# Expert-unit pipeline in the overlapped rounds: rounds and order of the gate, up and down parts

A Trainium2 kernel in raw Bass, reviewed for correctness before it was run.

## The reference

~~~python
import numpy as np
import jax
import jax.numpy as jnp
def _softmax(x, axis=-1):
    return jax.nn.softmax(x, axis=axis)
def _gelu(x):
    return jax.nn.gelu(x, approximate=True)
def _silu(x):
    return jax.nn.silu(x)
def _sigmoid(x):
    return jax.nn.sigmoid(x)
def _layernorm(x, axis=-1, eps=1e-05):
    m = jnp.mean(x, axis=axis, keepdims=True)
    v = jnp.var(x, axis=axis, keepdims=True)
    return (x - m) / jnp.sqrt(v + eps)
def _scatter_add(tgt, idx, src, axis=0):
    return tgt.at[idx].add(src)
def _segment_sum(src, seg, n):
    return jax.ops.segment_sum(src, seg, n)
kernel_name = 'mk_sandwich_d1_jaxref_r8_2fe901'
def setup_inputs(seed: int=0):
    np.random.seed(seed)
    _w = jnp.asarray
    def _L0_attn_setup():
        import jax, jax.numpy as jnp
        import numpy as np
        DIM = 128
        HEADS = 16
        HEAD_DIM = DIM // HEADS
        THRESH = 0.29514
        SHARP = 15.0
        LN_EPS = 1e-05
        NORM_EPS = 1e-12
        def _l2norm(t):
            n = jnp.sqrt(jnp.sum(t * t, axis=-1, keepdims=True))
            return t / jnp.maximum(n, NORM_EPS)
        key = jax.random.key(seed)
        ks = jax.random.split(key, 8)
        s = 1.0 / np.sqrt(DIM)
        sg = 1.0 / np.sqrt(HEAD_DIM)
        return {'x': jax.random.normal(ks[0], (2, 256, DIM), dtype=jnp.float32), 'Wq': jax.random.uniform(ks[1], (DIM, DIM), jnp.float32, -s, s), 'Wk': jax.random.uniform(ks[2], (DIM, DIM), jnp.float32, -s, s), 'Wv': jax.random.uniform(ks[3], (DIM, DIM), jnp.float32, -s, s), 'gq': jax.random.uniform(ks[4], (HEAD_DIM,), jnp.float32, -sg, sg), 'gk': jax.random.uniform(ks[5], (HEAD_DIM,), jnp.float32, -sg, sg), 'Wo': jax.random.uniform(ks[6], (DIM, DIM), jnp.float32, -s, s), 'bo': jax.random.uniform(ks[7], (DIM,), jnp.float32, -s, s), 'ln_w': jnp.ones((DIM,), jnp.float32), 'ln_b': jnp.zeros((DIM,), jnp.float32)}
    _L0_attn_in = _L0_attn_setup()
    def _L0_ffn_setup():
        import jax, jax.numpy as jnp
        import numpy as np
        B, S, D, F, E, K = (4, 256, 128, 512, 8, 2)
        FS = 128
        LN_EPS = 1e-05
        def _swiglu(x, gu_w, dn_w):
            gate, up = jnp.split(x @ gu_w, 2, axis=-1)
            gate = jnp.clip(gate, -10.0, 10.0)
            return jax.nn.silu(gate) * up @ dn_w
        key = jax.random.key(seed)
        ks = jax.random.split(key, 6)
        s = 0.02
        return {'x': jax.random.normal(ks[0], (B, S, D), jnp.float32), 'ln_gamma': jnp.ones((D,), jnp.float32), 'ln_beta': jnp.zeros((D,), jnp.float32), 'router_w': jax.random.normal(ks[1], (D, E), jnp.float32) * s, 'gate_up_w': jax.random.normal(ks[2], (E, D, 2 * F), jnp.float32) * s, 'down_w': jax.random.normal(ks[3], (E, F, D), jnp.float32) * s, 'shared_gate_up_w': jax.random.normal(ks[4], (D, 2 * FS), jnp.float32) * s, 'shared_down_w': jax.random.normal(ks[5], (FS, D), jnp.float32) * s}
    _L0_ffn_in = _L0_ffn_setup()
    _d = {'L0_attn_x': _L0_attn_in['x'], 'L0_attn_Wq': _L0_attn_in['Wq'], 'L0_attn_Wk': _L0_attn_in['Wk'], 'L0_attn_Wv': _L0_attn_in['Wv'], 'L0_attn_gq': _L0_attn_in['gq'], 'L0_attn_gk': _L0_attn_in['gk'], 'L0_attn_Wo': _L0_attn_in['Wo'], 'L0_attn_bo': _L0_attn_in['bo'], 'L0_attn_ln_w': _L0_attn_in['ln_w'], 'L0_attn_ln_b': _L0_attn_in['ln_b'], 'L0_ffn_ln_gamma': _L0_ffn_in['ln_gamma'], 'L0_ffn_ln_beta': _L0_ffn_in['ln_beta'], 'L0_ffn_router_w': _L0_ffn_in['router_w'], 'L0_ffn_gate_up_w': _L0_ffn_in['gate_up_w'], 'L0_ffn_down_w': _L0_ffn_in['down_w'], 'L0_ffn_shared_gate_up_w': _L0_ffn_in['shared_gate_up_w'], 'L0_ffn_shared_down_w': _L0_ffn_in['shared_down_w']}
    _x0 = _d['L0_attn_x']
    _d['L0_attn_x'] = jax.random.normal(jax.random.fold_in(jax.random.key(seed), 1), (1, 2048, 128), dtype=_x0.dtype)
    del _x0
    return _d
def reference(L0_attn_x, L0_attn_Wq, L0_attn_Wk, L0_attn_Wv, L0_attn_gq, L0_attn_gk, L0_attn_Wo, L0_attn_bo, L0_attn_ln_w, L0_attn_ln_b, L0_ffn_ln_gamma, L0_ffn_ln_beta, L0_ffn_router_w, L0_ffn_gate_up_w, L0_ffn_down_w, L0_ffn_shared_gate_up_w, L0_ffn_shared_down_w):
    def _L0_attn_ref(x, Wq, Wk, Wv, gq, gk, Wo, bo, ln_w, ln_b):
        import jax, jax.numpy as jnp
        import numpy as np
        DIM = 128
        HEADS = 16
        HEAD_DIM = DIM // HEADS
        THRESH = 0.29514
        SHARP = 15.0
        LN_EPS = 1e-05
        NORM_EPS = 1e-12
        def _l2norm(t):
            n = jnp.sqrt(jnp.sum(t * t, axis=-1, keepdims=True))
            return t / jnp.maximum(n, NORM_EPS)
        B, T, D = x.shape
        mu = jnp.mean(x, axis=-1, keepdims=True)
        var = jnp.mean((x - mu) ** 2, axis=-1, keepdims=True)
        x_norm = (x - mu) / jnp.sqrt(var + LN_EPS) * ln_w + ln_b
        def split_heads(t):
            return t.reshape(B, T, HEADS, HEAD_DIM).transpose(0, 2, 1, 3)
        q = _l2norm(split_heads(x_norm @ Wq))
        k = _l2norm(split_heads(x_norm @ Wk))
        v = split_heads(x @ Wv)
        align = jnp.einsum('bhtd,bhsd->bhts', q, k)
        resonance = jax.nn.sigmoid((align - THRESH) * SHARP)
        gate_q = jnp.einsum('bhtd,d->bht', q, gq)
        gate_k = jnp.einsum('bhsd,d->bhs', k, gk)
        modulation = resonance * gate_q[..., :, None] * gate_k[..., None, :]
        collapse = jnp.einsum('bhts,bhsd->bhtd', modulation, v)
        collapse = collapse.transpose(0, 2, 1, 3).reshape(B, T, D)
        return collapse @ Wo + bo
    def _L0_ffn_ref(x, ln_gamma, ln_beta, router_w, gate_up_w, down_w, shared_gate_up_w, shared_down_w):
        import jax, jax.numpy as jnp
        import numpy as np
        B, S, D, F, E, K = (4, 256, 128, 512, 8, 2)
        FS = 128
        LN_EPS = 1e-05
        def _swiglu(x, gu_w, dn_w):
            gate, up = jnp.split(x @ gu_w, 2, axis=-1)
            gate = jnp.clip(gate, -10.0, 10.0)
            return jax.nn.silu(gate) * up @ dn_w
        b, s, d = x.shape
        xf = x.reshape(-1, d)
        mu = jnp.mean(xf, axis=-1, keepdims=True)
        var = jnp.var(xf, axis=-1, keepdims=True)
        xn = (xf - mu) * jax.lax.rsqrt(var + LN_EPS) * ln_gamma + ln_beta
        logits = xn @ router_w
        probs = jax.nn.softmax(logits, axis=-1)
        topv, topi = jax.lax.top_k(probs, K)
        topv = topv / jnp.sum(topv, axis=-1, keepdims=True)
        comb = jnp.sum(jax.nn.one_hot(topi, E, dtype=xn.dtype) * topv[..., None], axis=1)
        out = jnp.zeros_like(xf)
        for e in range(E):
            out = out + comb[:, e:e + 1] * _swiglu(xn, gate_up_w[e], down_w[e])
        out = out + _swiglu(xn, shared_gate_up_w, shared_down_w)
        return out.reshape(b, s, d)
    x = L0_attn_x
    x = x + _layernorm(_L0_attn_ref(_layernorm(x, axis=-1), L0_attn_Wq, L0_attn_Wk, L0_attn_Wv, L0_attn_gq, L0_attn_gk, L0_attn_Wo, L0_attn_bo, L0_attn_ln_w, L0_attn_ln_b), axis=-1)
    x = x + _layernorm(_L0_ffn_ref(_layernorm(x, axis=-1), L0_ffn_ln_gamma, L0_ffn_ln_beta, L0_ffn_router_w, L0_ffn_gate_up_w, L0_ffn_down_w, L0_ffn_shared_gate_up_w, L0_ffn_shared_down_w), axis=-1)
    return x
_drawn_inputs = setup_inputs
def setup_inputs(seed=0):
    import zlib
    import numpy as np
    out = dict(_drawn_inputs(seed))
    spreads = {'L0_attn_ln_w': (1.0, 0.2),
     'L0_attn_ln_b': (0.0, 0.1),
     'L0_ffn_ln_gamma': (1.0, 0.2),
     'L0_ffn_ln_beta': (0.0, 0.1)}
    factors = {}
    for name, (base, spread) in spreads.items():
        noise = np.random.default_rng([zlib.crc32(name.encode()), seed]).standard_normal(out[name].shape)
        drawn = base * np.exp(spread * noise) if base else spread * noise
        out[name] = jnp.asarray(drawn.astype(out[name].dtype))
    for name, factor in factors.items():
        out[name] = (out[name] * factor).astype(out[name].dtype)
    return out
~~~

## The kernel before

This version passed the check below.

Parts that the change does not touch are left out, as marked.

~~~python
from contextlib import ExitStack
import concourse.bass as bass
from concourse import mybir
P = 128
T = 2048
D = 128
H = 16
HD = D // H
SLOTS = 4
G = 4
NG = H // G
TB = 512
SUB = TB // P
NB = T // TB
ST = T // P
E = 8
F = 512
FC = F // P
NT = 15
NU = NT + 1
WE = 2 * F + FC * D
GS, DS = 3, 5
ROUNDS = NG * ST
LAG = 3
THRESH, SHARP, EPS, NORM_EPS = 0.29514, 15.0, 1e-5, 1e-12
QK_SCALE = 64.0
RSQRT_MAGIC = 1597463007.0
F32 = mybir.dt.float32
F32R = mybir.dt.float32r
F16 = mybir.dt.float16
BF16 = mybir.dt.bfloat16
I32 = mybir.dt.int32
U32 = mybir.dt.uint32
ALU = mybir.AluOpType
ACT = mybir.ActivationFunctionType
AX_X = mybir.AxisListType.X
LOW_SLOT, HIGH_AGAIN, LOW_AGAIN = (1, 2), (2, 1), (3, 3)
C_ID, C_MA, C_MB, C_IO = 0, P, 2 * P, 3 * P
C_FULL, C_UPTO, C_TILE = C_IO + E, C_IO + E + SUB, C_IO + E + SUB + E * E
V_LNW, V_LNB, V_GAM, V_BET, V_GQ, V_GK, V_BO = 0, 1, 2, 3, 4, 5, 5 + HD
V_GROW, V_BROW = V_BO + D, V_BO + 2 * D
NCONST, NVEC = C_TILE + NT, 5 + HD + 3 * D
K_IDENT, K_UNDER, K_ONES = 0, P, 2 * P
S_X, S_W, S_D, S_HI, S_LO, S_SIG, S_PROD, S_OUT, S_GAM, S_BET, S_RX = range(11)
X_TOP, HID_BITS = 14, 22
OUT_ROUND, TURN_ROUND, ROUTE_ROUND, RANK_ROUND, SHARED_ROUND, FINISH_ROUND = 1, 8, 10, 12, 13, 16
FIRST_UNIT, LAST_UNIT = 22, 59
PROJECT_ROUND = 63
MAX_ROUND, BOUND_ROUND, SCALE_ROUND, SPLIT_ROUND = 17, 26, 29, 33
PROLOGUE = [("tokens", 0), ("project", 0), ("tokens", 1), ("square", 0), ("project", 1), ("high", 0),
            ("square", 1), ("turn", 0), ("tokens", 2), ("rounds", 1), ("high", 1), ("project", 2),
            ("square", 2), ("turn", 1), ("tokens", 3), ("rounds", 1), ("high", 2), ("project", 3), ("rounds", 1),
            ("square", 3), ("turn", 2), ("rounds", 2), ("high", 3), ("rounds", 3), ("turn", 3)]
WIDE_FROM, WIDE_TO = 9, 60
def score_pair(n):
    return (n - 2 * WIDE_FROM) % 3 if 2 * WIDE_FROM <= n < 2 * WIDE_TO else n % 2
def scores_before(n):
    return max([m + 1 for m in range(n) if score_pair(m) == score_pair(n)], default=0)
def unit_round(u, part):
    if u == 0:
        return (SHARED_ROUND, FIRST_UNIT - 1, SHARED_ROUND + 1)[part]
    return FIRST_UNIT + (3 * (u - 1) + part) * (LAST_UNIT + 1 - FIRST_UNIT) // (3 * NT)
def build(nc, x, wqkv, vecs, consts, ident16, wo, router, gu, down, out):
    ctx = ExitStack()
    with ctx:
        def sb(name, shape, dt=F32):
            return ctx.enter_context(nc.sbuf_tensor(name, shape, dt))
        def sem(name):
            return ctx.enter_context(nc.semaphore(name))
        const_sb = sb("const_sb", [P, NCONST])
        vec_sb = sb("vec_sb", [P, NVEC])
        id16 = sb("id16", [P, 3 * P], F16)
        wo_sb = sb("wo_sb", [P, NG, D])
        rw_sb = sb("rw_sb", [P, E])
        hid_hi = sb("hid_hi", [P, LAG, TB], F16)
        hid_lo = sb("hid_lo", [P, LAG, TB], F16)
        vg = sb("vg", [P, ST, H, HD])
        qT = sb("qT", [P, NG, TB], F16)
        coll = sb("coll", [P, NG, TB])
        gate_q = sb("gate_q", [P, TB])
        gq_parts = sb("gq_parts", [P, 8])
        gq16 = sb("gq16", [P, 3], BF16)
        gm_a = sb("gm_a", [P, P], BF16)
        gm_b = sb("gm_b", [P, P], BF16)
        gm_t = sb("gm_t", [P, P])
        sig_bias = sb("sig_bias", [P, 1])
        tok = sb("tok", [P, SUB, D])
        xn_hi = sb("xn_hi", [P, TB], F16)
        xn_lo = sb("xn_lo", [P, TB], F16)
        xrow = sb("xrow", [P, SUB, 2 * D], F16)
        xT = sb("xT", [P, 3, 2 * P], F16)
        gu_ring = sb("gu_ring", [P, GS, 4 * F], F16)
        dn_ring = sb("dn_ring", [P, DS, 2 * FC * D], F16)
        gu_shared = sb("gu_shared", [P, 4 * P], F16)
        dn_shared = sb("dn_shared", [P, 2 * D], F16)
        y_tok = sb("y_tok", [P, 2, SUB, D])
        wmax = sb("wmax", [P, 2, E + 1])
        bound = sb("bound", [P, 3])
        bounds = sb("bounds", [P, P * 3])
        scl = sb("scl", [P, 11])
        pw = sb("pw", [P, 2, 3])
        grow = sb("grow", [P, 2, D])
        rws = sb("rws", [P, E])
        bst = sb("bst", [P, ST - SUB, 6])
        mv = sb("mv", [P, ST, 2])
        small = sb("small", [P, 3, SUB])
        var12 = sb("var12", [P, 2, ST])
        fac12 = sb("fac12", [P, 2, ST])
        fac_t = sb("fac_t", [P, 2, ST])
        fac2 = sb("fac2", [P, ST])
        logit = sb("logit", [P, SUB, E])
        top = sb("top", [P, SUB, 8])
        topi = sb("topi", [P, SUB, 8], U32)
        topf = sb("topf", [P, SUB, 2])
        pause = sb("pause", [P, 1])
        tdiff = sb("tdiff", [P, SUB])
        twt = sb("twt", [P, 2, 2, SUB])
        hot = sb("hot", [P, 2, SUB, E])
        mask = sb("mask", [P, SUB, E], F16)
        full = sb("full", [P, E, SUB])
        tiles = sb("tiles", [P, E])
        upto = sb("upto", [P, E, E])
        ends = sb("ends", [P, E])
        starts = sb("starts", [P, E])
        place = sb("place", [P, SUB, E])
        picked = sb("picked", [P, 2, SUB, E])
        slotf = sb("slotf", [P, 2 * SUB])
        slot = sb("slot", [P, 2, 2 * SUB], U32)
        over = sb("over", [P, NT, E])
        tilef = sb("tilef", [P, NT])
        tile_e = sb("tile_e", [P, NT], I32)
        work = sb("work", [P, E * WE + 3 * P])
        gate_c = [work[:, n * TB:(n + 1) * TB] for n in (0, 1)]
        prod = [work[:, n * TB:(n + 1) * TB] for n in (2, 3)]
        sg = [work[:, n * TB:(n + 1) * TB] for n in (4, 5)]
        hid = [work[:, n * TB:(n + 1) * TB] for n in (6, 7)]
        x1 = [work[:, n * TB:(n + 1) * TB].rearrange("p (s d) -> p s d", s=SUB) for n in (8, 9)]
        acc, result, xa = [work[:, n * TB:(n + 1) * TB].rearrange("p (s d) -> p s d", s=SUB) for n in (10, 11, 12)]
        xnT = work[:, 13 * TB:14 * TB]
        y_out = work[:, 14 * TB:14 * TB + NT * D].rearrange("p (n d) -> p n d", d=D)
        xg = work[:, 18 * TB:18 * TB + NT * D].bitcast(F16).rearrange("p (n d) -> p n d", d=2 * D)
        def gu_in(e):
            return work[:, e * WE:e * WE + (2 * F if e < E else 2 * P)]
        def down_in(e):
            return work[:, e * WE + 2 * F:(e + 1) * WE] if e < E else work[:, e * WE + 2 * P:e * WE + 3 * P]
        kT = sb("kT", [P, NG, T], F16)
        res = sb("res", [P, 2, G, TB])
        NQK = 2 * SUB * H
        with ExitStack() as pro_ctx:
            def scratch(name, shape, dt=F32):
                return pro_ctx.enter_context(nc.sbuf_tensor(name, shape, dt))
            x_sb = scratch("x_sb", [P, ST, D])
            w_qkv = scratch("w_qkv", [P, 3 * D])
            lnb_all = scratch("lnb_all", [P, P])
            b_qk = scratch("b_qk", [P, 2 * D])
            ssq = scratch("ssq", [P, NQK])
            rn = scratch("rn", [P, NQK])
            rn_t = scratch("rn_t", [P, NQK])
            gk_prod = scratch("gk_prod", [P, SUB * H, HD])
            gk_s = scratch("gk_s", [P, SUB * H])
            pwork = scratch("pwork", [P, 12 * TB])
        hT = pwork[:, 0:TB]
        raw = [m.rearrange("p (s n) -> p s n", s=SUB)
               for m in (pwork[:, TB:4 * TB], coll[:, 0:3, :].rearrange("p g t -> p (g t)"))]
        q_out = y_tok[:].rearrange("p n s d -> p (n s d)").bitcast(F16).rearrange("p (g t) -> p g t", g=NG)
        qk = pwork[:, 4 * TB:6 * TB].rearrange("p (w n) -> p w n", w=2)
        sq = pwork[:, 6 * TB:8 * TB].rearrange("p (n d) -> p n d", d=HD)
        split = pwork[:, 8 * TB:12 * TB].bitcast(F16).rearrange(
            "p (w n s d) -> p w n s d", w=2, s=SLOTS, d=HD)
        q_dram = nc.dram_tensor("q_dram", (NB, P, NG, TB), F16).ap()
        gu_dram = nc.dram_tensor("gu_dram", (E, P, 4 * F), F16).ap()
        dn_dram = nc.dram_tensor("dn_dram", (E, P, 2 * FC * D), F16).ap()
        bound_dram = nc.dram_tensor("bound_dram", (P * 3,), F32).ap()
        xs_dram = nc.dram_tensor("xs_dram", (NT * P, 2 * D), F16).ap()
        ys_dram = nc.dram_tensor("ys_dram", (NT * P, D), F32).ap()
        S = ctx.enter_context(nc.psum_tensor("S", [P, G, TB], F32))
        AV = ctx.enter_context(nc.psum_tensor("AV", [P, TB], F32))
        GB = ctx.enter_context(nc.psum_tensor("GB", [P, TB], F32))
        UO = ctx.enter_context(nc.psum_tensor("UO", [P, 2, TB], F32))
        UB, OB = UO[:, 0, :], UO[:, 1, :]
# ... lines 181 to 537 left out
        def _(pe):
# ... lines 539 to 627 left out
                for j in range(SUB):
                    mm = nc.tensor.transpose(UB[:, j * P:(j + 1) * P], tok[:, j, :], ident)
                mm.then_inc(n2_mm, 1)
            def route(i):
                pe.wait_ge(xn_ready, i * 3)
                for j in range(SUB):
                    mm = nc.tensor.matmul(OB[:, j * E:(j + 1) * E], xnT[:, j * P:(j + 1) * P], rws[:], start=True, stop=True)
                mm.then_inc(router_mm, 1)
            def rank(i):
                pe.wait_ge(mask_ready, i)
                under, ones = id16[:, K_UNDER:K_UNDER + P], id16[:, K_ONES:K_ONES + P]
                for j in range(SUB):
                    for m in range(j + 1):
                        nc.tensor.matmul(OB[:, j * E:(j + 1) * E], under if m == j else ones, mask[:, m, :], start=m == 0, stop=m == j)
                for m in range(SUB):
                    mm = nc.tensor.matmul(OB[:, SUB * E:(SUB + 1) * E], ones, mask[:, m, :], start=m == 0, stop=m == SUB - 1)
                mm.then_inc(rank_mm, 1)
            def turn_tile(i, t):
                pe.wait_ge(tiles_in[tile_group(t)], i * 16)
                if t >= 2 and late(i):
                    pe.wait_ge(tile_turned, (i - 1) * NT + t - 1)
                elif t >= 2:
                    pe.wait_ge(tile_turned, (i - 1) * NT + t)
                    pe.wait_ge(y_ready, (i - 1) * NU + max(t - 1 - LAG, 0))
                for w in (0, 1):
                    mm = nc.tensor.transpose(tile_bank(i, t)[:, w * P:(w + 1) * P], xg[:, t, w * P:(w + 1) * P], id16[:, K_IDENT:K_IDENT + P])
                mm.then_inc(tile_mm, 1)
            def three_passes(bank, w_hi, w_lo, v_hi, v_lo, first=True, last=True):
                for n, (w, v) in enumerate(((w_hi, v_hi), (w_hi, v_lo), (w_lo, v_hi))):
                    mm = nc.tensor.matmul(bank, w, v, start=first and n == 0, stop=last and n == 2)
                return mm
            def expand(bank, u, m, w):
                if u == 0:
                    g = gu_shared[:].rearrange("p (h w n) -> p h w n", h=2, w=2)
                    return three_passes(bank, g[:, 0, w, :], g[:, 1, w, :], xn_hi[:], xn_lo[:])
                g = gu_ring[:, m % GS, :].rearrange("p (h w n) -> p h w n", h=2, w=2)
                v = xT[:, (u - 1) % 3, :]
                for c in range(FC):
                    f = slice(c * P, (c + 1) * P)
                    mm = three_passes(bank[:, f], g[:, 0, w, f], g[:, 1, w, f], v[:, 0:P], v[:, P:2 * P])
                return mm
            def gate_up(i, u, part, gate_reader):
                n, m = (i - 1) * NU + u, (i - 1) * NT + u - 1
                if part == 0:
                    if late(i) and u > 0:
                        gate_reader = (gate_clipped, n - 1)
                    pe.wait_ge(*gate_reader)
                    if u == 0:
                        pe.wait_ge(xn_ready, i * 3)
                        pe.wait_ge(weights_split, E + 1)
                    else:
                        pe.wait_ge(tile_turned, m + 1)
                        pe.wait_ge(gu_loaded[m % GS], (m // GS + 1) * 16)
                    expand(gate_bank(i, u), u, m, 0).then_inc(gate_mm, 1)
                    return gate_clipped, n + 1
                if part == 1:
                    if u >= LAG:
                        hidden_out(i, u - LAG)
                    for t in turned_with(u):
                        turn_tile(i, t)
                    return gate_reader
                if u > 0:
                    pe.wait_ge(prod_ready, n - 1 if late(i) else n)
                if u == (4 if late(i) else 3):
                    pe.wait_ge(y_ready, (i - 1) * NU + 1)
                expand(up_bank(i, u), u, m, 1).then_inc(up_mm, 1)
                return gate_reader
            def hidden_out(i, u):
                n, m = (i - 1) * NU + u, (i - 1) * NT + u - 1
                pe.wait_ge(hid_split, n + 1)
                if u == 0:
                    pe.wait_ge(prod_ready, n + LAG)
                    for j in range(SUB):
                        t = slice(j * P, (j + 1) * P)
                        mm = three_passes(UB[:, j * D:(j + 1) * D], hid_hi[:, u % LAG, t], hid_lo[:, u % LAG, t],
                                          dn_shared[:, 0:D], dn_shared[:, D:2 * D])
                    mm.then_inc(down_mm, 1)
                    return
                pe.wait_ge(dn_loaded[m % DS], (m // DS + 1) * 16)
                if late(i):
                    if u >= 3:
                        pe.wait_ge(y_ready, n - 1)
                else:
                    pe.wait_ge(y_ready, n)
                    pe.wait_ge(tile_turned, (i - 1) * NT + turned_until(u + LAG - 1))
                w = dn_ring[:, m % DS, :].rearrange("p (h c d) -> p h c d", h=2, c=FC)
                for c in range(FC):
                    t = slice(c * P, (c + 1) * P)
                    mm = three_passes(y_bank(i, u), hid_hi[:, u % LAG, t], hid_lo[:, u % LAG, t], w[:, 0, c, :], w[:, 1, c, :],
                                      c == 0, c == FC - 1)
                mm.then_inc(down_mm, 1)
            def rounds(i, experts, first=0):
                reader = (gateb_copied, i * NG) if experts else (qk_copied, 4 * NB)
                for k in range(first, ROUNDS):
                    scores(i, k)
                    if experts:
                        if k == OUT_ROUND:
                            project_last(i)
                        if k == TURN_ROUND:
                            turn_tokens(i)
                        if k == ROUTE_ROUND:
                            route(i)
                        if k == RANK_ROUND:
                            rank(i)
                        for u in range(NU):
                            for part in (0, 1, 2):
                                if unit_round(u, part) == k:
                                    reader = gate_up(i, u, part, reader)
                        if LAST_UNIT < k <= LAST_UNIT + LAG:
                            hidden_out(i, NU - LAG + k - LAST_UNIT - 1)
                    if k == PROJECT_ROUND:
                        project_first(i, (y_ready, i * NU) if experts else (qk_copied, 4 * NB))
                    if k > 0:
                        values(i, k - 1)
                    elif i > 0:
                        values(i - 1, ROUNDS - 1)
                    if k % ST == ST - 1:
                        gate_rows(i, k // ST, reader)
                        reader = (gateb_copied, i * NG + k // ST + 1)
            done, tokens, projected, turned = 0, 0, 0, 0
            for what, b in PROLOGUE:
                if what == "tokens":
                    turn_hidden(b, turned)
                    tokens += 1
                elif what == "project":
                    project_qkv(b, turned)
                    projected += 1
                elif what == "turn":
                    turn_qk(b, projected, tokens)
                    turned += 1
                elif what == "rounds":
                    for k in range(done, done + b):
                        scores(0, k)
                        if k > 0:
                            values(0, k - 1)
                    done += b
            rounds(0, False, done)
            for i in range(1, NB):
                rounds(i, True)
            values(NB - 1, ROUNDS - 1)
            project_last(NB)
            turn_tokens(NB)
            route(NB)
            reader = (gateb_copied, NB * NG)
            rank(NB)
            for u in range(NU):
                for part in (0, 2, 1) if u == 0 else (0, 1, 2):
                    reader = gate_up(NB, u, part, reader)
            for u in range(NU - LAG, NU):
                hidden_out(NB, u)
        @block.vector
        def _(dve):
            v = nc.vector
            v.memset(sig_bias[:], -SHARP * THRESH).then_inc(setup, 1)
            v.memset(AV[:], 0.0).then_inc(setup, 1)
            v.memset(pause[:], 0.0).then_inc(out_saved, 16)
            s_var, s_t, s_fac = (small[:, n, :] for n in range(3))
            def stats(link, src, first=0, count=SUB):
                for j in range(count):
                    ins = v.bn_stats(bst[:, j, :], src(j))
                    if j < count - 1:
                        link.count(ins)
                    else:
                        link(ins, alone=True)
                aggregate(link, first, count)
            def aggregate(link, first=0, count=SUB):
                for j in range(count):
                    ins = v.bn_aggr(mv[:, first + j, :], bst[:, j, :])
                    if j < count - 1:
                        link.count(ins)
                    else:
                        link(ins)
            def variance(link, out, j0, j1, second):
                e = (1.0 + EPS, EPS * EPS) if second else (1.0, EPS)
                link(v.tensor_scalar(out, mv[:, j0:j1, 1], *e, ALU.mult, ALU.add))
            link = Steps(dve, pro, 0)
            def norms(j0, j1):
                stats(link, lambda j: x_sb[:, j0 + j, :], j0, j1 - j0)
                for n in (0, 1):
                    variance(link, var12[:, n, j0:j1], j0, j1, n)
                rsqrt(link, var12[:, :, j0:j1], fac12[:, :, j0:j1], fac_t[:, :, j0:j1])
                if j0 == 0:
                    dve.wait_ge(in_const, 3 * 16)
                    v.tensor_copy(lnb_all[:], col(V_LNB).to_broadcast([P, P])).then_inc(setup, 1)
                link(v.tensor_tensor(fac2[:, j0:j1], fac12[:, 0, j0:j1], var12[:, 0, j0:j1], ALU.mult))
                link(v.tensor_tensor(fac2[:, j0:j1], fac2[:, j0:j1], fac12[:, 1, j0:j1], ALU.mult))
            def tokens(b):
                wait(dve, hT_mm, b)
                for j in range(b * SUB, (b + 1) * SUB):
                    v.tensor_scalar(tok[:, j % SUB, :], x_sb[:, j, :], mv[:, j, 0:1], fac12[:, 0, j:j + 1],
                                    ALU.subtract, ALU.mult).then_inc(h_ready, 1)
            def set_up():
                dve.wait_ge(bias_mm, 1)
                v.tensor_copy(b_qk[:], GB[:, 0:2 * D]).then_inc(setup, 1)
                v.tensor_scalar(w_qkv[:, 0:2 * D], w_qkv[:, 0:2 * D], col(V_LNW), None, ALU.mult).then_inc(setup, 1)
            def gate_weights():
                v.tensor_copy(gq16[:, 0:1], col(V_GQ)).then_inc(setup, 1)
                dve.wait_ge(setup, 6)
                link(v.tensor_tensor(gq_parts[:, 0:1], col(V_GQ), gq16[:, 0:1], ALU.subtract))
                link(v.tensor_copy(gq16[:, 1:2], gq_parts[:, 0:1]))
                link(v.tensor_tensor(gq_parts[:, 1:2], gq_parts[:, 0:1], gq16[:, 1:2], ALU.subtract))
                link(v.tensor_copy(gq16[:, 2:3], gq_parts[:, 1:2]))
                link(v.tensor_copy(gq_parts[:, 2:5], gq16[:, 0:3]))
                link(v.tensor_scalar(gm_t[:], const_sb[:, C_MA:C_MA + P], gq_parts[:, 2:3], None, ALU.mult))
                v.scalar_tensor_tensor(out=gm_a[:], in0=const_sb[:, C_MB:C_MB + P], scalar=gq_parts[:, 3:4], in1=gm_t[:],
                                       op0=ALU.mult, op1=ALU.add).then_inc(setup, 1)
                v.tensor_scalar(gm_b[:], const_sb[:, C_MA:C_MA + P], gq_parts[:, 4:5], None, ALU.mult).then_inc(setup, 1)
            unit_k = qk[:, 1, :].rearrange("p (n d) -> p n d", d=HD)
            unit_q = qk[:, 0, :].rearrange("p (n d) -> p n d", d=HD)
            def unit(b):
                wait(dve, hi_ready, b * 2)
# ... lines 839 to 957 left out
            def places(i, link):
# ... lines 959 to 975 left out
                v.tensor_scalar(tile_e[:], tilef[:], float(E - 1), None, ALU.min).then_inc(tile_ready, 1)
            def hidden(i, u, part):
                n = (i - 1) * NU + u
                if part == 0:
                    dve.wait_ge(gate_mm, n + 1)
                    if u >= 2:
# ... lines 982 to 1012 left out
            def drain(i, n):
                if n < 2:
                    hidden_low(i, NU - 2 + n)
                outputs(i, NU - LAG + n)
            def unit_part(i, u, part):
                if part == 0:
                    hidden(i, u, 0)
                elif part == 1:
                    if not late(i):
                        for t in turned_with(u):
                            tile_copied(i, t)
                    if u >= 2:
                        hidden_low(i, u - 2)
                    if u >= LAG:
                        outputs(i, u - LAG)
                else:
                    hidden(i, u, 2)
            def weight_max(e):
                if e % 3 == 0:
                    dve.wait_ge(in_weights[e // 3], 3 * 32)
                for n, src in enumerate((gu_in(e), down_in(e))):
                    link.count(v.tensor_reduce(wmax[:, n, e:e + 1], src, AX_X, ALU.max, apply_absolute_value=True))
            def bound_all():
                link.after(link.n)
                link.count(v.tensor_reduce(bound[:, 1:3], wmax[:], AX_X, ALU.max))
                link(v.tensor_reduce(bound[:, 0:1], vec_sb[:, V_GAM:V_BET + 1], AX_X, ALU.add, apply_absolute_value=True))
                v.tensor_scalar(bound[:, 0:1], bound[:, 0:1], 11.32, None, ALU.mult).then_inc(bound_ready, 1)
            def scale_all():
                dve.wait_ge(in_bounds, 16)
                power, inverse = pw[:, 0, :], pw[:, 1, :]
                link(v.tensor_reduce(power, bounds[:].rearrange("p (q n) -> p n q", n=3), AX_X, ALU.max))
                link(v.tensor_scalar(power, power, 2.0 ** -40, 2.0 ** 40, ALU.max, ALU.min))
                link(v.tensor_scalar(power.bitcast(I32), power.bitcast(I32), 0x7F800000, None, ALU.bitwise_and))
                link(v.tensor_scalar(inverse.bitcast(I32), power.bitcast(I32), -1.0, float(254 << 23), ALU.mult, ALU.add))
                def col_of(n):
                    return scl[:, n:n + 1]
                link(v.tensor_scalar(scl[:, S_X:S_D + 1], inverse, 2.0 ** X_TOP, None, ALU.mult))
                link(v.tensor_scalar(col_of(S_RX), power[:, 0:1], 2.0 ** -X_TOP, None, ALU.mult))
                link(v.tensor_tensor(col_of(S_HI), col_of(S_X), col_of(S_W), ALU.mult))
                link(v.tensor_tensor(col_of(S_SIG), power[:, 0:1], power[:, 1:2], ALU.mult))
                link(v.tensor_scalar(col_of(S_SIG), col_of(S_SIG), 2.0 ** (-2 * X_TOP), None, ALU.mult))
                link(v.tensor_scalar(col_of(S_LO), col_of(S_HI), -10.0, None, ALU.mult))
                link(v.tensor_scalar(col_of(S_HI), col_of(S_HI), 10.0, None, ALU.mult))
                link(v.tensor_scalar(col_of(S_PROD), col_of(S_SIG), 2.0 ** -HID_BITS, None, ALU.mult))
                link(v.tensor_tensor(col_of(S_OUT), col_of(S_SIG), power[:, 2:3], ALU.mult))
                link(v.tensor_scalar(col_of(S_OUT), col_of(S_OUT), 2.0 ** (HID_BITS - X_TOP), None, ALU.mult))
                link(v.tensor_scalar(scl[:, S_GAM:S_BET + 1], vec_sb[:, V_GAM:V_BET + 1], col_of(S_X), None, ALU.mult))
                link(v.tensor_scalar(grow[:], vec_sb[:, V_GROW:V_GROW + 2 * D].rearrange("p (n d) -> p n d", n=2), col_of(S_X), None, ALU.mult))
                dve.wait_ge(in_w, 2 * 16)
                link(v.tensor_scalar(rws[:], rw_sb[:], col_of(S_RX), None, ALU.mult))
            def split_weights(e):
                if e < E:
                    gu_to, dn_to = gu_ring[:, e % GS, :], dn_ring[:, e % GS, :]
                    if e == 0:
                        dve.wait_ge(xs_cleared, 16)
                    if e >= GS:
                        dve.wait_ge(weights_saved[e % GS], e // GS * 32)
                else:
                    gu_to, dn_to = gu_shared[:], dn_shared[:]
                hi = []
                for s, to, src in ((S_W, gu_to, gu_in(e)), (S_D, dn_to, down_in(e))):
                    w = to.shape[1] // 2
                    link.count(v.tensor_scalar(to[:, 0:w], src, scale(s), None, ALU.mult))
                    hi.append(link.n)
                for n, (s, to, src) in enumerate(((S_W, gu_to, gu_in(e)), (S_D, dn_to, down_in(e)))):
                    w = to.shape[1] // 2
                    link.after(hi[n])
                    ins = v.scalar_tensor_tensor(out=to[:, w:2 * w], in0=src, scalar=scale(s), in1=to[:, 0:w],
                                                 op0=ALU.mult, op1=ALU.subtract)
                    if n == 0:
                        link.count(ins)
                    else:
                        ins.then_inc(weights_split, 1)
            def finish(i, link):
                dve.wait_ge(y_gathered, i * 2 * SUB * 16)
                for n in (0, 1):
                    for j in range(SUB):
                        link.count(v.scalar_tensor_tensor(out=acc[:, j, :], in0=y_tok[:, n, j, :], scalar=twt[:, i % 2, n, j:j + 1],
                                                          in1=acc[:, j, :], op0=ALU.mult, op1=ALU.add))
                    link.after(link.n)
                stats(link, lambda j: acc[:, j, :])
                variance(link, s_var, 0, SUB, False)
                rsqrt(link, s_var, s_fac, s_t)
                for j in range(SUB):
                    link.count(v.tensor_scalar(acc[:, j, :], acc[:, j, :], mv[:, j, 0:1], s_fac[:, j:j + 1],
                                               ALU.subtract, ALU.mult))
                link.after(link.n)
                dve.wait_ge(out_saved, i * 16)
                v.tensor_tensor(result, acc, x1[i % 2], ALU.add).then_inc(out_ready, 1)
            def gates(i, g):
                dve.wait_ge(gateb_mm, i * NG + g + 1)
                wait(dve, coll_ready, i * NG + g)
                v.tensor_scalar(gate_q[:], GB[:], 1.0 / QK_SCALE, None, ALU.mult).then_inc(gateb_copied, 1)
            def rounds(i, experts):
                for k in range(ROUNDS):
                    if experts:
                        if k == OUT_ROUND:
                            attention_out(i, link)
                        if k == TURN_ROUND:
                            expert_in(i, link)
                        if k == ROUTE_ROUND:
                            choose(i, link)
                        if k == RANK_ROUND:
                            places(i, link)
                        if k == FINISH_ROUND and i > 1:
                            finish(i - 1, link)
                        for u in range(NU):
                            for part in (0, 1, 2):
                                if unit_round(u, part) == k:
                                    unit_part(i, u, part)
                        if LAST_UNIT < k <= LAST_UNIT + LAG:
                            drain(i, k - LAST_UNIT - 1)
                    else:
                        if MAX_ROUND <= k < MAX_ROUND + E + 1:
                            weight_max(k - MAX_ROUND)
                        if k == BOUND_ROUND:
                            bound_all()
                        if k == SCALE_ROUND:
                            scale_all()
                        if k >= SPLIT_ROUND and (k - SPLIT_ROUND) % 2 == 0 and k < SPLIT_ROUND + 2 * (E + 1):
                            split_weights((k - SPLIT_ROUND) // 2)
                    if k % ST == 0 and k > 0:
                        collapse(i, k // ST - 1)
                    elif k == 0 and i > 0:
                        collapse(i - 1, NG - 1)
                    if k % ST == ST - 1:
                        gates(i, k // ST)
            rounds(0, False)
            for i in range(1, NB):
                rounds(i, True)
            collapse(NB - 1, NG - 1)
            attention_out(NB, link)
            expert_in(NB, link)
            choose(NB, link)
            places(NB, link)
            finish(NB - 1, link)
            for u in range(NU):
                for part in (0, 2, 1) if u == 0 else (0, 1, 2):
                    unit_part(NB, u, part)
            for n in range(LAG):
                drain(NB, n)
            finish(NB, link)
def _layout(inputs):
    import numpy as np
    a = {k[3:]: np.asarray(v) for k, v in inputs.items()}
    f = np.float32
    rows = np.arange(P)
    same_head = rows[:, None] // 32 == rows[None, :] // 32
    first = (rows[:, None] % 32) < 16
    consts = np.concatenate([np.eye(P), same_head & first, same_head & ~first,
                             np.broadcast_to(np.arange(E), (P, E)), np.broadcast_to(P * np.arange(SUB), (P, SUB)),
                             np.broadcast_to(np.tri(E).reshape(1, -1), (P, E * E)),
                             np.broadcast_to(np.arange(NT), (P, NT))], axis=1).astype(f)
    half = np.concatenate([np.eye(P), np.triu(np.ones((P, P)), 1), np.ones((P, P))], axis=1).astype(np.float16)
    gq = np.tile(a["attn_gq"], P // HD)[:, None]
    gk = np.broadcast_to(a["attn_gk"], (P, HD))
    bo = np.broadcast_to(a["attn_bo"], (P, D))
    vecs = np.concatenate([a["attn_ln_w"][:, None], a["attn_ln_b"][:, None], a["ffn_ln_gamma"][:, None],
                           a["ffn_ln_beta"][:, None], gq, gk, bo] + [
                               np.broadcast_to(a[n], (P, D)) for n in ("ffn_ln_gamma", "ffn_ln_beta")], axis=1)
    wo = np.zeros((G, 32, NG, D), f)
    wo[:, :HD] = a["attn_Wo"].reshape(NG, G, HD, D).transpose(1, 2, 0, 3)
    gu = np.concatenate([a["ffn_gate_up_w"].transpose(1, 0, 2).reshape(D, E * 2 * F), a["ffn_shared_gate_up_w"]], axis=1)
    down = np.concatenate([a["ffn_down_w"].reshape(E * FC, P, D), a["ffn_shared_down_w"][None]]).transpose(1, 0, 2)
    down = down.reshape(P, (E * FC + 1) * D)
    return {
        "x": a["attn_x"].reshape(ST, P, D).transpose(1, 0, 2),
        "wqkv": np.concatenate([a["attn_Wq"], a["attn_Wk"], a["attn_Wv"]], axis=1),
        "vecs": vecs, "consts": consts, "ident16": half,
        "wo": wo.reshape(P, NG, D), "router": a["ffn_router_w"], "gu": gu, "down": down,
    }
def kernel(**inputs):
    import numpy as _np
    import concourse.bacc as _bacc
    from concourse import mybir as _mybir
    from concourse.bass_utils import run_bass_kernel_spmd as _run
    nc = _bacc.Bacc("TRN2", target_bir_lowering=False, num_devices=1)
    arrays, args = {}, []
    for name, a in _layout(inputs).items():
        a = _np.ascontiguousarray(a)
        arrays[f"in_{name}"] = a
        args.append(nc.dram_tensor(f"in_{name}", a.shape, _mybir.dt.from_np(a.dtype), kind="ExternalInput").ap())
    args.append(nc.dram_tensor("out_0", (P, ST, D), _mybir.dt.float32, kind="ExternalOutput").ap())
    build(nc, *args)
    r = _run(nc, [arrays], core_ids=[0])
    got = r.results[0]["out_0"]
    return got.transpose(1, 0, 2).reshape(1, T, D)
~~~

## The change

The change spreads each expert unit with u >= 1 over two attention rounds. The gate product and the up product (parts 0 and 2) share a round. The down product of an older unit and the tile transposes (part 1) follow in a later round. The PE and vector loops both visit the parts in the order 0, 2, 1, so they stay in step, and the gate and up matmuls of one unit run back to back.

~~~diff
--- before.py
+++ after.py
@@ -58,9 +58,9 @@
     return max([m + 1 for m in range(n) if score_pair(m) == score_pair(n)], default=0)
 def unit_round(u, part):
     if u == 0:
         return (SHARED_ROUND, FIRST_UNIT - 1, SHARED_ROUND + 1)[part]
-    return FIRST_UNIT + (3 * (u - 1) + part) * (LAST_UNIT + 1 - FIRST_UNIT) // (3 * NT)
+    return FIRST_UNIT + (2 * (u - 1) + part % 2) * (LAST_UNIT + 1 - FIRST_UNIT) // (2 * NT)
 def build(nc, x, wqkv, vecs, consts, ident16, wo, router, gu, down, out):
     ctx = ExitStack()
     with ctx:
         def sb(name, shape, dt=F32):
@@ -729,9 +729,9 @@
                             route(i)
                         if k == RANK_ROUND:
                             rank(i)
                         for u in range(NU):
-                            for part in (0, 1, 2):
+                            for part in (0, 2, 1):
                                 if unit_round(u, part) == k:
                                     reader = gate_up(i, u, part, reader)
                         if LAST_UNIT < k <= LAST_UNIT + LAG:
                             hidden_out(i, NU - LAG + k - LAST_UNIT - 1)
@@ -1116,9 +1116,9 @@
                             places(i, link)
                         if k == FINISH_ROUND and i > 1:
                             finish(i - 1, link)
                         for u in range(NU):
-                            for part in (0, 1, 2):
+                            for part in (0, 2, 1):
                                 if unit_round(u, part) == k:
                                     unit_part(i, u, part)
                         if LAST_UNIT < k <= LAST_UNIT + LAG:
                             drain(i, k - LAST_UNIT - 1)
~~~

## The check

The check is the build for the chip, then a run in the instruction-level simulator with its race detector on. The run must end, and the outputs must be finite and agree with the reference within bounds. The ways it can end:

A. it passes
B. a data race: two accesses to the same memory (SBUF, PSUM or DRAM) that nothing orders, a PSUM bank conflict among them
C. a semaphore race: a wait that different increments can meet, or an increment or clear that is not ordered with a wait and can change what the wait sees
D. deadlock or hang: instructions wait on each other for ever, whether the build finds the cycle, the simulator stops, or the run times out
E. NaN or inf turns up in an output or on the way
F. wrong values: finite, but they differ from the reference by more than the check allows
G. a read of memory that was never written or still holds another tile's data, or an access out of bounds
H. the build refuses the kernel: no space, an operand or instruction that the hardware rules do not allow, or a check of the builder such as low-precision accumulation
I. the chip stops the program with an error

## The review, before the run

**New schedule.** For u >= 1, parts 0 and 2 fall in round `22 + (u-1)*76//30` and part 1 in `22 + (2u-1)*38//30`. The half step is 38/30 > 1, so no two half steps share a round.
- u=1 uses rounds 22 and 23, u=2 uses 24 and 25, u=3 uses 27 and 28, and u=15 uses 57 and 58.
- The drains at 60 to 62 and `PROJECT_ROUND` 63 still come after. Unit 0 keeps rounds 13, 14 and 21.
- So the program order on PE and on the vector engine changes from 0, 1, 2 to 0, 2, 1 for every u >= 1 in blocks i = 1 to 3. The tail for `NB` keeps 0, 1, 2.

**gate_up part 0.** It waits on the gate reader, `tile_turned` at m+1 and `gu_loaded`. The transposes are still issued in part 1 of earlier units, which still precedes part 0 of unit u+1. `gate_reader` is returned unchanged by parts 1 and 2, so threading it through the new order is harmless. Safe.

**turn_tile and hidden_out for u >= 1.** Both run in part 1 in the same relative order as before. Their waits on `tile_turned`, and on `y_ready` at n, count only earlier part 1 work. Safe.

**hid_hi/hid_lo ring (LAG = 3).** `hidden_low(i, u - 2)` and `outputs(i, u - LAG)` are both still in part 1 on the vector engine, and PE waits `hid_split >= n+1`. The body of `hidden` is not shown, so part 2 of unit u now running before `hidden_low(u-2)` deserves some suspicion. It matters only if execution gets that far.

**UB, the up bank: the place to trust least.** `hidden_out(i, 0)` writes `UB[:, j*D:(j+1)*D]` after `prod_ready >= n + LAG`. That wait means the up products of units 0, 1 and 2 have been consumed. In the old order, part 1 of u=3 issued this shared-expert output. Part 2 of u=3 then waited until the vector engine had read it, before writing the up product:
`if u == (4 if late(i) else 3): pe.wait_ge(y_ready, (i - 1) * NU + 1)`.

The change leaves this condition alone and moves part 2 ahead of part 1. With i=1 and u=3:
- PE in round 27 runs part 0, then part 2. Part 2 waits `prod_ready >= 3`, which units 0 to 2 can meet, and then `y_ready >= 1`.
- `y_ready` counts one per `outputs` call. `hidden_out(i,u)` waits for n, and `project_first` waits for `i * NU`, which is 16 per block. No unit has been output before this point, so it stands at 0.
- The first increment needs `outputs(1, 0)`. That needs the `down_mm` increment of `hidden_out(1, 0)`.
- `hidden_out(1, 0)` comes from `if u >= LAG: hidden_out(i, u - LAG)` in part 1 of u=3. That is PE round 28, behind the blocked wait in the same in-order stream.

PE therefore waits on its own later instruction. The vector engine closes a second cycle. It now runs `hidden(i, 3, 2)`, which needs the up matmul of unit 3, before the part 1 call of `outputs(i, 0)`. ScalarE and the DMA queues cannot issue that matmul, so nothing frees PE.

No earlier unit meets this. For u=1 and u=2 part 1 issues no `hidden_out`, and part 2 has no `y_ready` wait. The late value of 4 does not help, because `late(i)` selects the tail and the overlapped blocks use 3. If `late` were true for those blocks too, part 2 of u=4 would follow part 1 of u=3 and the wait could be met. However, the separate non-late branch (`tile_copied` under `if not late(i)`) shows that the overlapped blocks are the other case.

**Races and numerics.** Operands, scales, shapes and PSUM start flags are unchanged. Without the stale wait, the up product of unit 3 and `hidden_out(i, 0)` would compete for UB, but the wait stops PE first. Allocation is untouched, so there is no reason for the build to refuse on space or operands.

Chances: A 3%, B 3%, C 1%, D 91%, E 0.3%, F 1%, G 0.3%, H 0.2%, I 0.2%.

Forecast: D

## The result

The version deadlocked.

~~~text
DeadlockException: Deadlock detected!
simulate(): machine quiescent with 44 timeline(s) still parked — deadlock:
  core 0 I-10820: parked on SemWait { wait: SyncWait { sync_type: semaphore, id: 179, ant_name: Some("up_mm"), wait_mode: sem_ge_imm, wait_value: Some(4), wait_reg: None }, receive_overhead_ns: 11 }
  core 0 I-12459: parked on SemWait { wait: SyncWait { sync_type: semaphore, id: 179, ant_name: Some("up_mm"), wait_mode: sem_ge_imm, wait_value: Some(4), wait_reg: None }, receive_overhead_ns: 0 }
  core 0 I-1633: parked on SemWait { wait: SyncWait { sync_type: semaphore, id: 181, ant_name: Some("prod_ready"), wait_mode: sem_ge_imm, wait_value: Some(4), wait_reg: None }, receive_overhead_ns: 8 }
  core 0 I-2545: parked on SemWait { wait: SyncWait { sync_type: semaphore, id: 165, ant_name: Some("score_mm"), wait_mode: sem_ge_imm, wait_value: Some(185), wait_reg: None }, receive_overhead_ns: 8 }
  core 0 I-2547: parked on DeviceAcquire { device: Engine { engine: Activation, component: WAIT_STAGE }, role: OTHER, parts: DeviceParts { mask: 65535, mode: 0 } }
  core 0 I-2549: parked on DeviceAcquire { device: Engine { engine: Activation, component: WAIT_STAGE }, role: OTHER, parts: DeviceParts { mask: 65535, mode: 0 } }
  core 0 I-2551: parked on DeviceAcquire { device: Engine { engine: Activation, component: WAIT_STAGE }, role: OTHER, parts: DeviceParts { mask: 65535, mode: 0 } }
  core 0 I-2553: parked on DeviceAcquire { device: Engine { engine: Activation, component: WAIT_STAGE }, role: OTHER, parts: DeviceParts { mask: 65535, mode: 0 } }
  core 0 I-5103: parked on DeviceAcquire { device: Engine { engine: PE, component: WAIT_STAGE }, role: OTHER, parts: DeviceParts { mask: 65535, mode: 0 } }
  core 0 I-5103: parked on SemWait { wait: SyncWait { sync_type: semaphore, id: 139, ant_name: Some("y_ready"), wait_mode: sem_ge_imm, wait_value: Some(1), wait_reg: None }, receive_overhead_ns: 29 }
  core 0 I-5104: parked on DeviceAcquire { device: Engine { engine: PE, component: WAIT_STAGE }, role: OTHER, parts: DeviceParts { mask: 65535, mode: 0 } }
  core 0 I-5105: parked on DeviceAcquire { device: Engine { engine: PE, component: WAIT_STAGE }, role: OTHER, parts: DeviceParts { mask: 65535, mode: 0 } }
  core 0 I-5106: parked on DeviceAcquire { device: Engine { engine: PE, component: WAIT_STAGE }, role: OTHER, parts: DeviceParts { mask: 65535, mode: 0 } }
  core 0 I-5107: parked on DeviceAcquire { device: Engine { engine: PE, component: WAIT_STAGE }, role: OTHER, parts: DeviceParts { mask: 65535, mode: 0 } }
[cut]
~~~

## The repair

A later version passed the same check. Against the failing version:

~~~diff
--- before.py
+++ after.py
@@ -53,19 +53,19 @@
             ("square", 3), ("turn", 2), ("rounds", 2), ("high", 3), ("rounds", 3), ("turn", 3)]
 WIDE_FROM, WIDE_TO = 9, 60
 def score_pair(n):
     return (n - 2 * WIDE_FROM) % 3 if 2 * WIDE_FROM <= n < 2 * WIDE_TO else n % 2
 def scores_before(n):
     return max([m + 1 for m in range(n) if score_pair(m) == score_pair(n)], default=0)
 def unit_round(u, part):
     if u == 0:
         return (SHARED_ROUND, FIRST_UNIT - 1, SHARED_ROUND + 1)[part]
-    return FIRST_UNIT + (2 * (u - 1) + part % 2) * (LAST_UNIT + 1 - FIRST_UNIT) // (2 * NT)
+    return FIRST_UNIT + (2 * (u - 1) + (part != 1)) * (LAST_UNIT + 1 - FIRST_UNIT) // (2 * NT)
 def build(nc, x, wqkv, vecs, consts, ident16, wo, router, gu, down, out):
     ctx = ExitStack()
     with ctx:
         def sb(name, shape, dt=F32):
             return ctx.enter_context(nc.sbuf_tensor(name, shape, dt))
         def sem(name):
             return ctx.enter_context(nc.semaphore(name))
         const_sb = sb("const_sb", [P, NCONST])
         vec_sb = sb("vec_sb", [P, NVEC])
@@ -724,19 +724,19 @@
                         if k == OUT_ROUND:
                             project_last(i)
                         if k == TURN_ROUND:
                             turn_tokens(i)
                         if k == ROUTE_ROUND:
                             route(i)
                         if k == RANK_ROUND:
                             rank(i)
                         for u in range(NU):
-                            for part in (0, 2, 1):
+                            for part in (1, 0, 2):
                                 if unit_round(u, part) == k:
                                     reader = gate_up(i, u, part, reader)
                         if LAST_UNIT < k <= LAST_UNIT + LAG:
                             hidden_out(i, NU - LAG + k - LAST_UNIT - 1)
                     if k == PROJECT_ROUND:
                         project_first(i, (y_ready, i * NU) if experts else (qk_copied, 4 * NB))
                     if k > 0:
                         values(i, k - 1)
                     elif i > 0:
@@ -1111,19 +1111,19 @@
                         if k == TURN_ROUND:
                             expert_in(i, link)
                         if k == ROUTE_ROUND:
                             choose(i, link)
                         if k == RANK_ROUND:
                             places(i, link)
                         if k == FINISH_ROUND and i > 1:
                             finish(i - 1, link)
                         for u in range(NU):
-                            for part in (0, 2, 1):
+                            for part in (1, 0, 2):
                                 if unit_round(u, part) == k:
                                     unit_part(i, u, part)
                         if LAST_UNIT < k <= LAST_UNIT + LAG:
                             drain(i, k - LAST_UNIT - 1)
                     else:
                         if MAX_ROUND <= k < MAX_ROUND + E + 1:
                             weight_max(k - MAX_ROUND)
                         if k == BOUND_ROUND:
                             bound_all()
~~~

## Which parts matter

Each of these was run through the same check:

- only the part of the repair at lines 62 to 62 (from `return FIRST_UNIT + (2 * (u - 1) + part % 2) * (LAST_UNIT + 1 - FIRST_`) of the failing version: passed the check
- only the part of the repair at lines 733 to 733 (from `for part in (0, 2, 1):`) of the failing version: deadlocked, as before
- only the part of the repair at lines 1120 to 1120 (from `for part in (0, 2, 1):`) of the failing version: deadlocked, as before

## Why

**The lines.** In `unit_round`, the new formula offsets by `part % 2`. For u >= 1 it gives parts 0 and 2 the half step 2(u-1) and part 1 the half step 2(u-1)+1. A half step is 38/30 rounds, so two half steps never share a round. For u = 3, parts 0 and 2 fall in round 22 + 4·38//30 = 27 and part 1 in round 22 + 5·38//30 = 28. The passing version had rounds 27, 27 and 28 for parts 0, 1 and 2, in that order.

**Code order on PE, block i = 1.** The waiter comes first, in round 27: part 2 of u = 3, which reads `if u == (4 if late(i) else 3): pe.wait_ge(y_ready, (i - 1) * NU + 1)`, that is `y_ready` >= 1. The holder comes later in the same stream, in round 28: part 1 of u = 3, which calls `hidden_out(i, u - LAG)` with unit 0. It ends in `mm.then_inc(down_mm, 1)`.

**The cycle.**
- The first `y_ready` increment follows the vector engine's `outputs(1, 0)`. Its body is left out, but the counts in the PE waits fit one increment per unit.
- That call needs the down product of unit 0, which PE issues only after the wait it is parked on.
- The vector engine also reaches `hidden(1, 3, 2)` in round 27, before `outputs(1, 0)` in round 28. By its place in the unit it needs the same blocked up product, though that part of its body is left out.

**The tool text.** PE's I-5103 is parked on `y_ready` with value 1, so i = 1. Two waiters want `up_mm` >= 4. Units 0, 1 and 2 give three increments, so the up product of unit 3 never completed. Other PE waits can also ask for `y_ready` >= 1: `hidden_out(1, 1)` comes later, and a `turn_tile` before this point would have met the same zero in the passing version. The `score_mm` wait for 185 agrees: 64 + 28 rounds of scores at two each make 184, if each round counts two.

**The repair.** The line with `(part != 1)` puts part 1 on the first half step and parts 0 and 2 on the second. For u = 3 that is round 27 for part 1 and round 28 for parts 0 and 2. PE now issues `hidden_out(1, 0)` before the wait, and the vector engine reaches `outputs(1, 0)` before `hidden(1, 3, 2)`. The wait is kept, so this cures the order and does not merely silence the check. The run with this line alone passed.

The two loop edits, from `(0, 2, 1)` to `(1, 0, 2)`, have no part in the cure. Each alone still deadlocked. For u >= 1 the loop order can only decide between parts in one round; part 1 never shares a round with parts 0 and 2, which keep their order. Unit 0's parts are in rounds 13, 21 and 14. Both loop edits together without the formula are not run; by this arithmetic they would deadlock.

**Not settled.** The owners of the `prod_ready` >= 4 wait and of both `up_mm` waits lie in lines left out, the part 2 body of `hidden` among them. What would follow from dropping or moving the `y_ready` wait is not run.

## On a chip

It would hang on a chip too. The Trainium skill, in "Debugging Trainium Hangs", names an unsatisfiable set of semaphore waits as a cause of hangs, and "TensorE: Matmul & The Clock Gate" says matmuls stay in program order and only weight loads may move ahead, so PE cannot reach the later down product. No chip run is shown.

## The review in hindsight

The forecast was right, and the review placed the fault exactly. The deciding step was to turn the formula into rounds for u = 3 and then ask which later instruction could raise `y_ready` above 0: "PE therefore waits on its own later instruction." The parked `y_ready` >= 1 on PE and the waits for `up_mm` >= 4 confirm it; the tool text does not say which engines hold the `up_mm` waits. It also closed the escape through `late(i)` with an argument that the tool's waits for `up_mm` >= 4 support, since the late value would have stopped PE one unit later, if at all.

One small flaw is the word in "Without the stale wait". The review itself says that this wait keeps the up product of unit 3 off UB until the shared output has been read, so it still guards the bank. The passing repair keeps it and moves the work that satisfies it ahead.

## What to carry to other kernels

When a change reorders stages of a software pipeline, list every wait in the stage that moved earlier, and find the instruction behind each increment it needs. If that instruction now comes later in the same engine's stream, directly or through another engine, the wait can never be met.

Work out the slot of each stage with real numbers before reading the inner loop order. Where stages land in different slots, the loop order decides nothing between them; here the runs with only a loop edit deadlocked as before.
